# Starting credits on four handshake semaphores of a two-layer graph-attention kernel, given by VectorE memsets, with every wait on them raised by one

A Trainium2 kernel in raw Bass, reviewed for correctness before it was run.

## The reference

~~~python
import numpy as np
import jax
import jax.numpy as jnp
def _softmax(x, axis=-1):
    return jax.nn.softmax(x, axis=axis)
def _gelu(x):
    return jax.nn.gelu(x, approximate=True)
def _silu(x):
    return jax.nn.silu(x)
def _sigmoid(x):
    return jax.nn.sigmoid(x)
def _layernorm(x, axis=-1, eps=1e-05):
    m = jnp.mean(x, axis=axis, keepdims=True)
    v = jnp.var(x, axis=axis, keepdims=True)
    return (x - m) / jnp.sqrt(v + eps)
def _scatter_add(tgt, idx, src, axis=0):
    return tgt.at[idx].add(src)
def _segment_sum(src, seg, n):
    return jax.ops.segment_sum(src, seg, n)
kernel_name = 'mk_adj_resnorm_d2_adj_r2_d3a5c9'
def setup_inputs(seed: int=0):
    np.random.seed(seed)
    _w = jnp.asarray
    def _rec_inputs():
        import jax
        import jax.numpy as jnp
        _gk = jax.random.key(seed)
        x = -0.0002928 + 1 * jax.random.normal(jax.random.fold_in(_gk, 1), (2048, 256), jnp.float32)
        _a = jax.random.bernoulli(jax.random.fold_in(_gk, 2), 0.000976562, (2048, 2048))
        adj = _a
        return (x, adj)
    x, adj = _rec_inputs()
    def _L0_gnn_setup():
        import jax, jax.numpy as jnp
        import numpy as np
        N = 4096
        D = 256
        NEG = -1e+30
        key = jax.random.key(seed)
        ks = jax.random.split(key, 5)
        neuron_states = jax.random.normal(ks[0], (N, D), dtype=jnp.float32)
        adjacency = jax.random.bernoulli(ks[1], 0.05, (N, N))
        Wq = jax.random.normal(ks[2], (D, D), dtype=jnp.float32) / np.sqrt(D)
        Wk = jax.random.normal(ks[3], (D, D), dtype=jnp.float32) / np.sqrt(D)
        Wv = jax.random.normal(ks[4], (D, D), dtype=jnp.float32) / np.sqrt(D)
        return {'neuron_states': neuron_states, 'adjacency': adjacency, 'Wq': Wq, 'Wk': Wk, 'Wv': Wv}
    _L0_gnn_all = _L0_gnn_setup()
    _L0_gnn_in = {k: v for k, v in _L0_gnn_all.items() if k in ('Wq', 'Wk', 'Wv')}
    del _L0_gnn_all
    def _L1_gnn_setup():
        import jax, jax.numpy as jnp
        import numpy as np
        N = 4096
        D = 256
        NEG = -1e+30
        key = jax.random.key(seed)
        ks = jax.random.split(key, 5)
        neuron_states = jax.random.normal(ks[0], (N, D), dtype=jnp.float32)
        adjacency = jax.random.bernoulli(ks[1], 0.05, (N, N))
        Wq = jax.random.normal(ks[2], (D, D), dtype=jnp.float32) / np.sqrt(D)
        Wk = jax.random.normal(ks[3], (D, D), dtype=jnp.float32) / np.sqrt(D)
        Wv = jax.random.normal(ks[4], (D, D), dtype=jnp.float32) / np.sqrt(D)
        return {'neuron_states': neuron_states, 'adjacency': adjacency, 'Wq': Wq, 'Wk': Wk, 'Wv': Wv}
    _L1_gnn_all = _L1_gnn_setup()
    _L1_gnn_in = {k: v for k, v in _L1_gnn_all.items() if k in ('Wq', 'Wk', 'Wv')}
    del _L1_gnn_all
    return {'x': x, 'adj': adj, 'L0_gnn_Wq': _L0_gnn_in['Wq'], 'L0_gnn_Wk': _L0_gnn_in['Wk'], 'L0_gnn_Wv': _L0_gnn_in['Wv'], 'L1_gnn_Wq': _L1_gnn_in['Wq'], 'L1_gnn_Wk': _L1_gnn_in['Wk'], 'L1_gnn_Wv': _L1_gnn_in['Wv']}
def reference(x, adj, L0_gnn_Wq, L0_gnn_Wk, L0_gnn_Wv, L1_gnn_Wq, L1_gnn_Wk, L1_gnn_Wv):
    import jax
    import jax.numpy as jnp
    def _L0_gnn_ref(neuron_states, adjacency, Wq, Wk, Wv):
        import jax, jax.numpy as jnp
        import numpy as np
        N = 4096
        D = 256
        NEG = -1e+30
        q = neuron_states @ Wq.T
        k = neuron_states @ Wk.T
        v = neuron_states @ Wv.T
        mask = adjacency.T
        scores = jnp.where(mask, q @ k.T, NEG)
        attn = jax.nn.softmax(scores, axis=1)
        attn = jnp.where(mask, attn, 0.0)
        return attn @ v
    def _L1_gnn_ref(neuron_states, adjacency, Wq, Wk, Wv):
        import jax, jax.numpy as jnp
        import numpy as np
        N = 4096
        D = 256
        NEG = -1e+30
        q = neuron_states @ Wq.T
        k = neuron_states @ Wk.T
        v = neuron_states @ Wv.T
        mask = adjacency.T
        scores = jnp.where(mask, q @ k.T, NEG)
        attn = jax.nn.softmax(scores, axis=1)
        attn = jnp.where(mask, attn, 0.0)
        return attn @ v
    x = _layernorm(x + _L0_gnn_ref(x, adj, L0_gnn_Wq, L0_gnn_Wk, L0_gnn_Wv), axis=-1)
    x = _layernorm(x + _L1_gnn_ref(x, adj, L1_gnn_Wq, L1_gnn_Wk, L1_gnn_Wv), axis=-1)
    return x
_drawn_inputs = setup_inputs
def setup_inputs(seed=0):
    import zlib
    import numpy as np
    out = dict(_drawn_inputs(seed))
    spreads = {}
    factors = {}
    for name, (base, spread) in spreads.items():
        noise = np.random.default_rng([zlib.crc32(name.encode()), seed]).standard_normal(out[name].shape)
        drawn = base * np.exp(spread * noise) if base else spread * noise
        out[name] = jnp.asarray(drawn.astype(out[name].dtype))
    for name, factor in factors.items():
        out[name] = (out[name] * factor).astype(out[name].dtype)
    return out
~~~

## The kernel before

This version passed the check below.

~~~python
import concourse.bass as bass
from concourse import mybir
from contextlib import ExitStack
F32 = mybir.dt.float32
BF16 = mybir.dt.bfloat16
FP8 = mybir.dt.float8e4
U8 = mybir.dt.uint8
U32 = mybir.dt.uint32
ALU = mybir.AluOpType
ACT = mybir.ActivationFunctionType
AX = mybir.AxisListType.X
P = 128
N = 2048
D = 256
T = N // P
H = D // P
LAYERS = 2
EPS = 1e-5
TRUE_AS_FP8 = 2.0 ** -9
NO_EDGE = -(2.0 ** 100)
def build(nc, x, adj, wq, wk, wv, out):
    ctx = ExitStack()
    with ctx:
        def sb(name, shape, dt):
            return ctx.enter_context(nc.sbuf_tensor(name, shape, dt))
        def pb(name, shape, dt):
            return ctx.enter_context(nc.psum_tensor(name, shape, dt))
        def sem(name):
            return ctx.enter_context(nc.semaphore(name))
        X = [sb(f"X{n}", [P, T, D], F32) for n in range(LAYERS + 1)]
        A = sb("A", [P, T, N // 4], U32)
        W = sb("W", [P, LAYERS, 3, H, D], F32)
        M = sb("M", [P, LAYERS, H, D], F32)
        WvT = sb("WvT", [P, LAYERS, H, D], F32)
        ident = sb("ident", [P, P], F32)
        no_edge_ident = sb("no_edge_ident", [P, P], BF16)
        stage = sb("stage", [P, D], F32)
        xT = sb("xT", [P, H, N], F32)
        qT = sb("qT", [P, H, P], F32)
        not_adj = sb("not_adj", [P, T, P // 4], U32)
        top = sb("top", [P, 1], F32)
        neg_top = sb("neg_top", [P, 1], F32)
        has_edge = sb("has_edge", [P, 1], F32)
        total = sb("total", [P, 1], F32)
        inv = sb("inv", [P, 1], F32)
        inv2 = sb("inv2", [P, 1], F32)
        prob = sb("prob", [P, N], F32)
        probT = sb("probT", [P, T, P], F32)
        yT = sb("yT", [P, H, P], F32)
        stats = sb("stats", [P, 6], F32)
        hrow = sb("hrow", [P, D], F32)
        st = sb("st", [P, T, 6], F32)
        mean2, gap, m2, mean, gap2, m2e, var_out = (sb(n, [P, T], F32) for n in "mean2 gap m2 mean gap2 m2e var_out".split())
        var_eps = sb("var_eps", [P, T], F32)
        std = sb("std", [P, T], F32)
        rstd = sb("rstd", [P, T], F32)
        S = pb("S", [P, N], F32)
        psT = [pb(f"psT{n}", [P, 4, P], F32) for n in range(2)]
        psA = pb("psA", [P, H, D], F32)
        psB = pb("psB", [P, H, D], F32)
        names = ("x_in w_in a_in ident_set consts m_ps m_sb wv_ps wv_sb staged xt_ps xt_sb q_ps q_sb slab scored "
                 "topped neg_topped exped t_ps t_act t_dve y_ps y_sb o_ps res stat moments summed inved inv2ed "
                 "var_ready std_ready rstd_ready normed stored ln kept").split()
        s = {n: sem(n) for n in names}
        block = ctx.enter_context(nc.Block())
        @block.sync
        def _(eng):
            for L in range(LAYERS):
                for n, w in enumerate((wq[L], wk[L], wv[L])):
                    eng.dma_start(W[:, L, n, :, :], w.rearrange("(h p) d -> p h d", p=P)).then_inc(s["w_in"], 16)
            eng.dma_start(X[0][:, :, :], x.rearrange("(t p) d -> p t d", p=P)).then_inc(s["x_in"], 16)
            for c in range(4):
                eng.dma_start(A[:, 4 * c:4 * c + 4, :],
                              adj[512 * c:512 * c + 512, :].rearrange("(t p) n -> p t n", p=P)).then_inc(s["a_in"], 16)
            eng.wait_ge(s["normed"], LAYERS * T)
            eng.dma_start(out.rearrange("(t p) d -> p t d", p=P), X[LAYERS][:, :, :]).then_inc(s["stored"], 16)
            eng.wait_ge(s["stored"], 16)
        @block.gpsimd
        def _(eng):
            eng.memset(ident[:, :], 0.0).then_inc(s["ident_set"], 1)
            eng.memset(no_edge_ident[:, :], 0.0).then_inc(s["ident_set"], 1)
            eng.wait_ge(s["ident_set"], 2)
            eng.affine_select(out=ident[:, :], in_=ident[:, :], compare_op=ALU.not_equal, fill=1.0,
                              base=0, pattern=[[-1, P]], channel_multiplier=1).then_inc(s["consts"], 1)
            eng.affine_select(out=no_edge_ident[:, :], in_=no_edge_ident[:, :], compare_op=ALU.not_equal,
                              fill=NO_EDGE / TRUE_AS_FP8, base=0, pattern=[[-1, P]],
                              channel_multiplier=1).then_inc(s["consts"], 1)
            for L in range(LAYERS):
                if L == 0:
                    eng.wait_ge(s["x_in"], 16)
                else:
                    eng.wait_ge(s["normed"], L * T)
                with eng.Fori(0, T) as t:
                    if True:
                        eng.wait_ge(s["xt_ps"], t + L * T)
                    eng.tensor_copy(stage[:, :], X[L][:, bass.ds(t, 1), :].rearrange("p a d -> p (a d)")).then_inc(s["staged"], 1)
                with eng.Fori(0, T) as t:
                    eng.wait_ge(s["res"], t + (L * T + 1))
                    eng.tensor_copy(X[L + 1][:, bass.ds(t, 1), :].rearrange("p a d -> p (a d)"), hrow[:, :]).then_inc(s["kept"], 1)
        @block.scalar
        def _(act):
            for L in range(LAYERS):
                act.wait_ge(s["m_ps"], L + 1)
                act.activation(M[:, L, :, :], psA[:, :, :], ACT.Copy).then_inc(s["m_sb"], 1)
                act.wait_ge(s["wv_ps"], L + 1)
                act.activation(WvT[:, L, :, :], psB[:, :, :], ACT.Copy).then_inc(s["wv_sb"], 1)
            for L in range(LAYERS):
                with act.Fori(0, T) as t:
                    act.wait_ge(s["xt_ps"], t + (L * T + 1))
                    act.activation(xT[:, :, bass.ds(t * P, P)], psA[:, 0, :].rearrange("p (h n) -> p h n", h=H),
                                   ACT.Copy).then_inc(s["xt_sb"], 1)
                with act.Fori(0, T) as t:
                    act.wait_ge(s["q_ps"], t + (L * T + 1))
                    act.activation(qT[:, :, :], psA[:, 0, :].rearrange("p (h n) -> p h n", h=H),
                                   ACT.Copy).then_inc(s["q_sb"], 1)
                    act.wait_ge(s["neg_topped"], t + (L * T + 1))
                    act.activation(prob[:, :], S[:, :], ACT.Exp, bias=neg_top[:, :],
                                   accum_out=total[:, :]).then_inc(s["exped"], 1)
                    for g in (1, 3):
                        act.wait_ge(s["t_ps"], t * 4 + (L * T * 4 + g + 1))
                        act.activation(probT[:, 4 * g:4 * g + 4, :], psT[1][:, :, :], ACT.Copy).then_inc(s["t_act"], 1)
                    act.wait_ge(s["y_ps"], t + (L * T + 1))
                    act.activation(yT[:, :, :], psB[:, 0, :].rearrange("p (h n) -> p h n", h=H),
                                   ACT.Copy).then_inc(s["y_sb"], 1)
                act.wait_ge(s["var_ready"], L + 1)
                act.activation(std[:, :], var_out[:, :], ACT.Sqrt).then_inc(s["std_ready"], 1)
        @block.vector
        def _(dve):
            dve.wait_ge(s["a_in"], 64)
            for L in range(LAYERS):
                with dve.Fori(0, T) as t:
                    dve.tensor_scalar(not_adj[:, :, :], A[:, :, bass.ds(t * (P // 4), P // 4)], 0x01010101, None,
                                      ALU.bitwise_xor).then_inc(s["slab"], 1)
                    dve.wait_ge(s["scored"], t + (L * T + 1))
                    dve.reduce_max(top[:, :], S[:, :], axis=AX).then_inc(s["topped"], 1)
                    dve.wait_ge(s["topped"], t + (L * T + 1))
                    dve.tensor_scalar(neg_top[:, :], top[:, :], -1.0, None, ALU.mult).then_inc(s["neg_topped"], 1)
                    dve.tensor_scalar(has_edge[:, :], top[:, :], NO_EDGE / 2, None, ALU.is_gt).then_inc(s["moments"], 1)
                    dve.wait_ge(s["exped"], t + (L * T + 1))
                    dve.reciprocal(inv[:, :], total[:, :]).then_inc(s["inved"], 1)
                    dve.wait_ge(s["inved"], t + (L * T + 1))
                    dve.tensor_tensor(inv2[:, :], inv[:, :], has_edge[:, :], ALU.mult).then_inc(s["inv2ed"], 1)
                    for g in (0, 2):
                        dve.wait_ge(s["t_ps"], t * 4 + (L * T * 4 + g + 1))
                        dve.tensor_copy(probT[:, 4 * g:4 * g + 4, :], psT[0][:, :, :]).then_inc(s["t_dve"], 1)
                    dve.wait_ge(s["o_ps"], t + (L * T + 1))
                    if True:
                        dve.wait_ge(s["kept"], t + L * T)
                    dve.scalar_tensor_tensor(out=hrow[:, :], in0=psA[:, 1, :], scalar=inv2[:, :],
                                             in1=X[L][:, bass.ds(t, 1), :].rearrange("p a d -> p (a d)"),
                                             op0=ALU.mult, op1=ALU.add).then_inc(s["res"], 1)
                    dve.wait_ge(s["res"], t + (L * T + 1))
                    dve.bn_stats(stats[:, :], hrow[:, :]).then_inc(s["stat"], 1)
                    dve.wait_ge(s["stat"], t + (L * T + 1))
                    dve.tensor_copy(st[:, bass.ds(t, 1), :].rearrange("p a d -> p (a d)"), stats[:, :]).then_inc(s["summed"], 1)
                dve.wait_ge(s["summed"], T * (L + 1))
                dve.tensor_tensor(mean2[:, :], st[:, :, 1], st[:, :, 4], ALU.add).then_inc(s["ln"], 1)
                dve.tensor_tensor(gap[:, :], st[:, :, 1], st[:, :, 4], ALU.subtract).then_inc(s["ln"], 1)
                dve.tensor_tensor(m2[:, :], st[:, :, 2], st[:, :, 5], ALU.add).then_inc(s["ln"], 1)
                dve.wait_ge(s["ln"], 7 * L + 3)
                dve.tensor_scalar(mean[:, :], mean2[:, :], 0.5, None, ALU.mult).then_inc(s["ln"], 1)
                dve.scalar_tensor_tensor(out=gap2[:, :], in0=gap[:, :], scalar=0.25, in1=gap[:, :],
                                         op0=ALU.mult, op1=ALU.mult).then_inc(s["ln"], 1)
                dve.tensor_scalar(m2e[:, :], m2[:, :], 1.0 / D, EPS, ALU.mult, ALU.add).then_inc(s["ln"], 1)
                dve.wait_ge(s["ln"], 7 * L + 6)
                dve.tensor_tensor(var_eps[:, :], m2e[:, :], gap2[:, :], ALU.add).then_inc(s["ln"], 1)
                dve.wait_ge(s["ln"], 7 * L + 7)
                dve.tensor_copy(var_out[:, :], var_eps[:, :]).then_inc(s["var_ready"], 1)
                dve.wait_ge(s["std_ready"], L + 1)
                dve.reciprocal(rstd[:, :], std[:, :]).then_inc(s["rstd_ready"], 1)
                dve.wait_ge(s["rstd_ready"], L + 1)
                dve.wait_ge(s["kept"], T * (L + 1))
                with dve.Fori(0, T) as t:
                    xn = X[L + 1][:, bass.ds(t, 1), :].rearrange("p a d -> p (a d)")
                    dve.tensor_scalar(xn, xn, mean[:, bass.ds(t, 1)], rstd[:, bass.ds(t, 1)],
                                      ALU.subtract, ALU.mult).then_inc(s["normed"], 1)
        @block.tensor
        def _(pe):
            pe.wait_ge(s["w_in"], 16 * 3 * LAYERS)
            pe.wait_ge(s["consts"], 2)
            for L in range(LAYERS):
                if L > 0:
                    pe.wait_ge(s["m_sb"], L)
                for h in range(H):
                    for e in range(H):
                        last = nc.tensor.matmul(psA[:, h, :], W[:, L, 0, e, h * P:h * P + P], W[:, L, 1, e, :],
                                                start=(e == 0), stop=(e == H - 1))
                last.then_inc(s["m_ps"], 1)
                if L > 0:
                    pe.wait_ge(s["wv_sb"], L)
                for h in range(H):
                    for e in range(H):
                        last = nc.tensor.transpose(psB[:, h, e * P:e * P + P], W[:, L, 2, e, h * P:h * P + P],
                                                   ident[:, :])
                last.then_inc(s["wv_ps"], 1)
            for L in range(LAYERS):
                with pe.Fori(0, T) as t:
                    pe.wait_ge(s["staged"], t + (L * T + 1))
                    if L == 0:
                        pe.wait_ge(s["m_sb"], LAYERS)
                    pe.wait_ge(s["xt_sb"], t + L * T)
                    for h in range(H):
                        last = nc.tensor.transpose(psA[:, 0, h * P:h * P + P], stage[:, h * P:h * P + P], ident[:, :])
                    last.then_inc(s["xt_ps"], 1)
                pe.wait_ge(s["xt_sb"], T * (L + 1))
                with pe.Fori(0, T) as t:
                    pe.wait_ge(s["res"], t + L * T)
                    pe.wait_ge(s["slab"], t + (L * T + 1))
                    for h in range(H):
                        for e in range(H):
                            last = nc.tensor.matmul(psA[:, 0, h * P:h * P + P], M[:, L, e, h * P:h * P + P],
                                                    xT[:, e, bass.ds(t * P, P)], start=(e == 0), stop=(e == H - 1))
                    last.then_inc(s["q_ps"], 1)
                    for j in range(T):
                        nc.tensor.matmul(S[:, j * P:j * P + P], not_adj[:, j, :].bitcast(FP8), no_edge_ident[:, :],
                                         start=(j % 4 == 0), stop=False, skip_group_check=True)
                    pe.wait_ge(s["q_sb"], t + (L * T + 1))
                    for h in range(H):
                        for c in range(4):
                            last = nc.tensor.matmul(S[:, c * 512:c * 512 + 512], qT[:, h, :],
                                                    xT[:, h, c * 512:c * 512 + 512], start=False, stop=(h == H - 1),
                                                    skip_group_check=True)
                    last.then_inc(s["scored"], 1)
                    pe.wait_ge(s["exped"], t + (L * T + 1))
                    for g in range(4):
                        if g == 2:
                            pe.wait_ge(s["t_dve"], t * 2 + (L * T * 2 + 1))
                        if g == 3:
                            pe.wait_ge(s["t_act"], t * 2 + (L * T * 2 + 1))
                        for k in range(4):
                            j = 4 * g + k
                            last = nc.tensor.transpose(psT[g % 2][:, k, :], prob[:, j * P:j * P + P], ident[:, :])
                        last.then_inc(s["t_ps"], 1)
                    pe.wait_ge(s["t_dve"], t * 2 + (L * T * 2 + 2))
                    pe.wait_ge(s["t_act"], t * 2 + (L * T * 2 + 2))
                    for h in range(H):
                        for j in range(T):
                            last = nc.tensor.matmul(psB[:, 0, h * P:h * P + P], X[L][:, j, h * P:h * P + P],
                                                    probT[:, j, :], start=(j == 0), stop=(j == T - 1))
                    last.then_inc(s["y_ps"], 1)
                    pe.wait_ge(s["y_sb"], t + (L * T + 1))
                    for h in range(H):
                        last = nc.tensor.matmul(psA[:, 1, :], yT[:, h, :], WvT[:, L, h, :],
                                                start=(h == 0), stop=(h == H - 1))
                    last.then_inc(s["o_ps"], 1)
def kernel(**inputs):
    import numpy as np
    import concourse.bacc as bacc
    from concourse.bass_utils import run_bass_kernel_spmd as run
    nc = bacc.Bacc("TRN2", target_bir_lowering=False, num_devices=1)
    arrays, ap = {}, {}
    for name, value in inputs.items():
        a = np.ascontiguousarray(value)
        if a.dtype == np.bool_:
            a = a.view(np.uint32)
        arrays[f"in_{name}"] = a
        ap[name] = nc.dram_tensor(f"in_{name}", a.shape, mybir.dt.from_np(a.dtype), kind="ExternalInput").ap()
    out = nc.dram_tensor("out", (N, D), F32, kind="ExternalOutput").ap()
    w = {k: [ap[f"L{L}_gnn_W{k}"] for L in range(LAYERS)] for k in "qkv"}
    build(nc, ap["x"], ap["adj"], w["q"], w["k"], w["v"], out)
    return run(nc, [arrays], core_ids=[0]).results[0]["out"]
~~~

## The change

Four semaphores (`xt_ps`, `xt_sb`, `res`, `kept`) guard single buffers that are reused on every loop trip, and the first trip used to wait for zero. The change gives each of them one starting credit. VectorE writes one column of a small `started` tile per semaphore and increments it. Every wait on the four goes up by one, so the first trip waits for a real increment and all later trips keep their old meaning.

~~~diff
--- before.py
+++ after.py
@@ -48,8 +48,9 @@
         probT = sb("probT", [P, T, P], F32)
         yT = sb("yT", [P, H, P], F32)
         stats = sb("stats", [P, 6], F32)
         hrow = sb("hrow", [P, D], F32)
+        started = sb("started", [P, 4], F32)
         st = sb("st", [P, T, 6], F32)
         mean2, gap, m2, mean, gap2, m2e, var_out = (sb(n, [P, T], F32) for n in "mean2 gap m2 mean gap2 m2e var_out".split())
         var_eps = sb("var_eps", [P, T], F32)
         std = sb("std", [P, T], F32)
@@ -91,12 +92,12 @@
                 else:
                     eng.wait_ge(s["normed"], L * T)
                 with eng.Fori(0, T) as t:
                     if True:
-                        eng.wait_ge(s["xt_ps"], t + L * T)
+                        eng.wait_ge(s["xt_ps"], t + L * T + 1)
                     eng.tensor_copy(stage[:, :], X[L][:, bass.ds(t, 1), :].rearrange("p a d -> p (a d)")).then_inc(s["staged"], 1)
                 with eng.Fori(0, T) as t:
-                    eng.wait_ge(s["res"], t + (L * T + 1))
+                    eng.wait_ge(s["res"], t + (L * T + 1) + 1)
                     eng.tensor_copy(X[L + 1][:, bass.ds(t, 1), :].rearrange("p a d -> p (a d)"), hrow[:, :]).then_inc(s["kept"], 1)
         @block.scalar
         def _(act):
             for L in range(LAYERS):
@@ -105,9 +106,9 @@
                 act.wait_ge(s["wv_ps"], L + 1)
                 act.activation(WvT[:, L, :, :], psB[:, :, :], ACT.Copy).then_inc(s["wv_sb"], 1)
             for L in range(LAYERS):
                 with act.Fori(0, T) as t:
-                    act.wait_ge(s["xt_ps"], t + (L * T + 1))
+                    act.wait_ge(s["xt_ps"], t + (L * T + 1) + 1)
                     act.activation(xT[:, :, bass.ds(t * P, P)], psA[:, 0, :].rearrange("p (h n) -> p h n", h=H),
                                    ACT.Copy).then_inc(s["xt_sb"], 1)
                 with act.Fori(0, T) as t:
                     act.wait_ge(s["q_ps"], t + (L * T + 1))
@@ -125,8 +126,10 @@
                 act.wait_ge(s["var_ready"], L + 1)
                 act.activation(std[:, :], var_out[:, :], ACT.Sqrt).then_inc(s["std_ready"], 1)
         @block.vector
         def _(dve):
+            for c, n in enumerate(("xt_ps", "xt_sb", "res", "kept")):
+                dve.memset(started[:, c:c + 1], 0.0).then_inc(s[n], 1)
             dve.wait_ge(s["a_in"], 64)
             for L in range(LAYERS):
                 with dve.Fori(0, T) as t:
                     dve.tensor_scalar(not_adj[:, :, :], A[:, :, bass.ds(t * (P // 4), P // 4)], 0x01010101, None,
@@ -144,13 +147,13 @@
                         dve.wait_ge(s["t_ps"], t * 4 + (L * T * 4 + g + 1))
                         dve.tensor_copy(probT[:, 4 * g:4 * g + 4, :], psT[0][:, :, :]).then_inc(s["t_dve"], 1)
                     dve.wait_ge(s["o_ps"], t + (L * T + 1))
                     if True:
-                        dve.wait_ge(s["kept"], t + L * T)
+                        dve.wait_ge(s["kept"], t + L * T + 1)
                     dve.scalar_tensor_tensor(out=hrow[:, :], in0=psA[:, 1, :], scalar=inv2[:, :],
                                              in1=X[L][:, bass.ds(t, 1), :].rearrange("p a d -> p (a d)"),
                                              op0=ALU.mult, op1=ALU.add).then_inc(s["res"], 1)
-                    dve.wait_ge(s["res"], t + (L * T + 1))
+                    dve.wait_ge(s["res"], t + (L * T + 1) + 1)
                     dve.bn_stats(stats[:, :], hrow[:, :]).then_inc(s["stat"], 1)
                     dve.wait_ge(s["stat"], t + (L * T + 1))
                     dve.tensor_copy(st[:, bass.ds(t, 1), :].rearrange("p a d -> p (a d)"), stats[:, :]).then_inc(s["summed"], 1)
                 dve.wait_ge(s["summed"], T * (L + 1))
@@ -168,9 +171,9 @@
                 dve.tensor_copy(var_out[:, :], var_eps[:, :]).then_inc(s["var_ready"], 1)
                 dve.wait_ge(s["std_ready"], L + 1)
                 dve.reciprocal(rstd[:, :], std[:, :]).then_inc(s["rstd_ready"], 1)
                 dve.wait_ge(s["rstd_ready"], L + 1)
-                dve.wait_ge(s["kept"], T * (L + 1))
+                dve.wait_ge(s["kept"], T * (L + 1) + 1)
                 with dve.Fori(0, T) as t:
                     xn = X[L + 1][:, bass.ds(t, 1), :].rearrange("p a d -> p (a d)")
                     dve.tensor_scalar(xn, xn, mean[:, bass.ds(t, 1)], rstd[:, bass.ds(t, 1)],
                                       ALU.subtract, ALU.mult).then_inc(s["normed"], 1)
@@ -197,15 +200,15 @@
                 with pe.Fori(0, T) as t:
                     pe.wait_ge(s["staged"], t + (L * T + 1))
                     if L == 0:
                         pe.wait_ge(s["m_sb"], LAYERS)
-                    pe.wait_ge(s["xt_sb"], t + L * T)
+                    pe.wait_ge(s["xt_sb"], t + L * T + 1)
                     for h in range(H):
                         last = nc.tensor.transpose(psA[:, 0, h * P:h * P + P], stage[:, h * P:h * P + P], ident[:, :])
                     last.then_inc(s["xt_ps"], 1)
-                pe.wait_ge(s["xt_sb"], T * (L + 1))
+                pe.wait_ge(s["xt_sb"], T * (L + 1) + 1)
                 with pe.Fori(0, T) as t:
-                    pe.wait_ge(s["res"], t + L * T)
+                    pe.wait_ge(s["res"], t + L * T + 1)
                     pe.wait_ge(s["slab"], t + (L * T + 1))
                     for h in range(H):
                         for e in range(H):
                             last = nc.tensor.matmul(psA[:, 0, h * P:h * P + P], M[:, L, e, h * P:h * P + P],
~~~

## The check

The check is the build for the chip, then a run in the instruction-level simulator with its race detector on. The run must end, and the outputs must be finite and agree with the reference within bounds. The ways it can end:

A. it passes
B. a data race: two accesses to the same memory (SBUF, PSUM or DRAM) that nothing orders, a PSUM bank conflict among them
C. a semaphore race: a wait that different increments can meet, or an increment or clear that is not ordered with a wait and can change what the wait sees
D. deadlock or hang: instructions wait on each other for ever, whether the build finds the cycle, the simulator stops, or the run times out
E. NaN or inf turns up in an output or on the way
F. wrong values: finite, but they differ from the reference by more than the check allows
G. a read of memory that was never written or still holds another tile's data, or an access out of bounds
H. the build refuses the kernel: no space, an operand or instruction that the hardware rules do not allow, or a check of the builder such as low-precision accumulation
I. the chip stops the program with an error

## The review, before the run

The change is confined to semaphore arithmetic. The questions are whether every wait moved, whether the credit can be confused with a working increment, and whether the credit can be blocked.

**Completeness of the shift.**
- `xt_ps` has two waits: GpSimd now `t + L * T + 1`, ScalarE now `t + (L * T + 1) + 1`.
- `xt_sb` has two waits, both on TensorE: `t + L * T + 1` and `T * (L + 1) + 1`.
- `res` has three waits: GpSimd and VectorE at `t + (L * T + 1) + 1`, TensorE at `t + L * T + 1`.
- `kept` has two waits, both on VectorE: `t + L * T + 1` and `T * (L + 1) + 1`.

No other wait in the file names these four. Each semaphore ends at 1 + 32 = 33, and the largest value waited for is 33. No wait is out of reach or one trip early.

**Two producers on one semaphore.** This place deserves the least trust. `xt_ps` is now raised by VectorE and TensorE, `xt_sb` by VectorE and ScalarE, and `kept` by VectorE and GpSimd. If a working increment could arrive before the credit, a wait could be met by the wrong one.
- `xt_ps`: the first TensorE increment follows `pe.wait_ge(s["staged"], 1)`. GpSimd raises `staged` only after `xt_ps >= 1`. Only the memset can supply that 1, so the order is memset, GpSimd copy, transpose.
- `xt_sb`: ScalarE's first increment needs `xt_ps >= 2`, hence the first transposes. TensorE issues those after `xt_sb >= 1`, which only the memset can supply.
- `kept`: GpSimd's first increment needs `res >= 2`, hence the first `scalar_tensor_tensor`. VectorE issues that after `kept >= 1`, which only the memset can supply.
- `res`: both increments are VectorE's. The second also needs `o_ps`, which TensorE raises after its own `res >= 1`.

The two producers are therefore ordered by happens-before on every semaphore, not by timing. The remaining risk is a detector that objects to any semaphore with two engines behind it.

**Later trips, t = 1 and L = 0.**
- GpSimd overwrites `stage` at `xt_ps >= 2`, when the first transposes have read it.
- TensorE overwrites `psA[:, 0, :]` at `xt_sb >= 2`, when ScalarE has drained it.
- VectorE overwrites `hrow` at `kept >= 2`, when GpSimd has copied it. Its own `bn_stats` read is closed by the `stat` wait.
- TensorE rewrites the bank of `psA` at `res >= 2`, when VectorE has read `psA[:, 1, :]`.

At the layer boundary GpSimd waits for `xt_ps >= 17`, which is 1 + 16. The next increment past each wait still depends on the waiter: VectorE cannot raise `res` to t + 3 before `kept >= t + 2`, which follows GpSimd's wait.

**Deadlock.** The four memsets are VectorE's first instructions, ahead of `dve.wait_ge(s["a_in"], 64)`, and wait for nothing. The credits cannot be held back by the adjacency load or by a cycle.

**Memory.** `started` is `[P, 4]` F32, 16 bytes per partition. Each memset writes its own column and nothing reads the tile, so there is no overlap and no uninitialised read. SBUF use is about 140 KiB per partition, well under the roughly 208 KiB that the Trainium skill's "SBUF — State Buffer" page gives as usable. No PSUM tensor is added.

**Build.** An fp32 memset of `[128, 1]` on VectorE is ordinary. The loop expressions gain one more constant add. A dead-code pass that dropped the memsets because `started` is unread would cause a hang, but each carries a semaphore update, so removal is unlikely.

**Numerics.** No arithmetic, accumulation flag, layout or dtype changes. The values are those of the version that passed.

Chances: A 86, B 2, C 6, D 3, E 0, F 1, G 0, H 2, I 0.

Forecast: A

## The result

The version passed the check.

## An earlier try

An earlier version of this change failed with a data race:

~~~text
RaceCondition: Single-core race (core 0)
WRITE(stats) without proper synchronization with prior op WRITE(stats) which is DVE instruction #1, but this WRITE is only synchronized with DVE instructions through #0.
Prior Instruction I-247 : DVE Memset out=[dt.float32@stats_set:[[6, 128], [1, 6]]] mode=Const constant=0  update:S[xt_ps]++1
Current Instruction I-248 : DVE Memset out=[dt.float32@stats_set:[[6, 128], [1, 6]]] mode=Const constant=0  update:S[xt_sb]++1
~~~

From that version to this one:

~~~diff
--- before.py
+++ after.py
@@ -49,6 +49,7 @@
         yT = sb("yT", [P, H, P], F32)
         stats = sb("stats", [P, 6], F32)
         hrow = sb("hrow", [P, D], F32)
+        started = sb("started", [P, 4], F32)
         st = sb("st", [P, T, 6], F32)
         mean2, gap, m2, mean, gap2, m2e, var_out = (sb(n, [P, T], F32) for n in "mean2 gap m2 mean gap2 m2e var_out".split())
         var_eps = sb("var_eps", [P, T], F32)
@@ -126,8 +127,8 @@
                 act.activation(std[:, :], var_out[:, :], ACT.Sqrt).then_inc(s["std_ready"], 1)
         @block.vector
         def _(dve):
-            for n in ("xt_ps", "xt_sb", "res", "kept"):
-                dve.memset(stats[:, :], 0.0).then_inc(s[n], 1)
+            for c, n in enumerate(("xt_ps", "xt_sb", "res", "kept")):
+                dve.memset(started[:, c:c + 1], 0.0).then_inc(s[n], 1)
             dve.wait_ge(s["a_in"], 64)
             for L in range(LAYERS):
                 with dve.Fori(0, T) as t:
~~~

## Which parts matter

Each of these was run through the same check:

- the change without its part at lines 95 to 109 (from `eng.wait_ge(s["xt_ps"], t + L * T)`) of the kernel before: failed with a data race ("RaceCondition: Single-core race (core 0) / WRITE(stage) without proper synchronization with prior op WRITE(stage) which is Pool instruction #10, but this WRITE is only synchronized with Pool instructions through #6. / Prior Instruction I-84 :  PL TensorCopy out=[dt.float32@stage_set:[[256, 128], [1, 256]]] in=[dt.float32@X0_set:R[Pool_tmp_89][[4096, 128], [1, 256]]]  update:S[staged]++1")
- the change without its part at lines 148 to 152 (from `dve.wait_ge(s["kept"], t + L * T)`) of the kernel before: failed with a data race ("RaceCondition: Single-core race (core 0) / READ(hrow) without proper synchronization with prior op WRITE(hrow) which is DVE instruction #13, but this READ is only synchronized with DVE instructions through #12. / Prior Instruction I-287 : DVE TensorScalarPtr out=[dt.float32@hrow_set:[[256, 128], [1, 256]]] in=[dt.float32@psA_set+256:[[512, 128], [1, 256]], dt.float32@inv2_set:[[1, 128], [1, 1]], dt.float32@X0_set:R[DVE_tmp_292][[4096, 128], [1, 256]]] op0=AluOpType.mult reverse0=False op1=AluOpType.add reverse1=False apply_transpose=False is_tensor_scala")
- the change without its part at lines 201 to 207 (from `pe.wait_ge(s["xt_sb"], t + L * T)`) of the kernel before: failed with a semaphore race ("SemaphoreRace: PE (I-468) waits for semaphore $111 xt_sb >= 1, which can be met by DVE (I-248) (incremented it to 1) and also by Activation (I-171) (incremented it to 2): on hardware the wait may pass after either.")

## Why

The change keeps two things true at once. Every wait on the four credited semaphores that stood for a piece of work still refers to the same piece, and no credit can be mistaken for that work.

**The credits themselves.** Four VectorE memsets run back to back with no wait between them. In the earlier try all four wrote `stats[:, :]`, and the run failed: the second write was "only synchronized with DVE instructions through #0" while the first was #1. Being on one engine in program order did not count as an order. This version writes `started[:, c:c + 1]`, one column for each memset. The writes do not overlap and nothing reads the tile, so nothing needs ordering. That was the only difference between the failing and the passing version.

**`stage` and the `xt_ps` waits.** GpSimd refills one buffer on each trip behind `eng.wait_ge(s["xt_ps"], t + L * T + 1)`. At L = 0, t = 1 the value is 2: the credit plus the first transposes. With the old value it would be 1, which the credit alone meets. The run with the two GpSimd waits and the ScalarE wait left at their old values failed with the unordered WRITE(stage) pair.

**`hrow` and the `res` wait on VectorE.** `bn_stats` reads what `scalar_tensor_tensor` has just written, on the same engine, behind `dve.wait_ge(s["res"], t + (L * T + 1) + 1)`. At L = 0, t = 0 that is 2. The old value of 1 is met by the credit before `hrow` is written. The run that restored this wait and the `kept` wait next to it failed with READ(hrow) against the prior WRITE(hrow). The Trainium skill's "VectorE: DVE Perf Modes" page agrees: the drain between Vector instructions does not make a same-engine read after write safe.

**Two producers on `xt_sb`.** VectorE gives the credit and ScalarE gives the working increments. They are ordered because TensorE waits for `t + L * T + 1`, which is 1 on its first trip, before the transposes that lead to ScalarE's first increment. Only the memset can supply that 1.

With the old wait of 0, TensorE does not wait for the credit, and no wait puts ScalarE's increment after it. A later wait for 1 can then be met by either. The run that restored the TensorE waits reported exactly this: `xt_sb >= 1` could be met "by DVE (I-248)" or "by Activation (I-171)". The raised first wait therefore does more than correct a count; it puts the two producers in order.

**Totals.** Each of the four gets 1 + 32 increments, and the largest wait on any of them is 33. No wait is out of reach.

**Not settled.**
- Each run restored several waits together, and one failure is printed for each. The `res` and ScalarE waits in the first part, the `kept` wait in the second, and the final `xt_sb` and the `res` wait in the third were not run alone.
- The layer-end wait `T * (L + 1) + 1` on `kept` has no run of its own. By count, the old value would be met one GpSimd copy early; not run.
- Raised waits without the memsets were also not run. In code order GpSimd would stop at `xt_ps >= 1` before its first `staged` increment, and TensorE would stop at `staged >= 1` before its first `xt_ps` increment.

## On a chip

No chip run is shown, so the order of these handshakes on hardware rests on the code's waits and the simulator's race detector. The Trainium skill's "VectorE: DVE Perf Modes" page warns that dense completion increments from several engines can deadlock trn2; nothing shown tests whether this kernel's rate of increments comes near that.

## The review in hindsight

The forecast was right. The deciding step was the pass over each semaphore with two producers, which ended "ordered by happens-before on every semaphore, not by timing". For `xt_sb` it named TensorE's wait for 1 as what puts the memset ahead of ScalarE's increment, and the run with that wait and the other two changed TensorE waits restored failed as a semaphore race between VectorE's increment and ScalarE's. The remaining doubt, a detector that objects to any semaphore with two engines behind it, is answered by the pass for this ordering.

Two places were thin. The line "Each memset writes its own column" closed the write-after-write question correctly but did not say that a shared target would race, which is how the earlier try failed. The `hrow` paragraph covered overwriting after `bn_stats` but not `bn_stats` reading the fresh write. The raised `res` wait on VectorE protects that read, and the review only listed it among the shifted waits.

## What to carry to other kernels

When a semaphore is given a starting credit, raise every wait on it. A wait above zero left at its old value is met one increment early, and in the runs above that exposed a buffer refill and a same-engine read. If the credit comes from a different engine than the working increments, find the wait that forces the credit to arrive first; in the run without it on `xt_sb` the detector reported a wait that either increment could meet. Give instructions that exist only to carry increments separate destinations, because two VectorE memsets of the same bytes with no wait between them were reported as a race.
